# A change to a kernel

A Trainium2 kernel in raw Bass. Each change is traced through the code before it is run; then its result is given, and at the end why.

## The inputs

From the reference program:

~~~python
kernel_name = 'mk_xattn_ffn_d4_seqx_r8_f832e8'
~~~

The reference program's inputs, by name, type and shape:

~~~text
x: float32 [8, 256, 128]
ctx_768: float32 [8, 512, 96]
L0_xattn_Wq: float32 [128, 128]
L0_xattn_bq: float32 [128]
L0_xattn_Wk: float32 [96, 128]
L0_xattn_bk: float32 [128]
L0_xattn_Wv: float32 [96, 128]
L0_xattn_bv: float32 [128]
L0_xattn_Wo: float32 [128, 128]
L0_xattn_bo: float32 [128]
L0_xattn_ln_gamma: float32 [128]
L0_xattn_ln_beta: float32 [128]
L0_ffn_ln_g: float32 [128]
L0_ffn_ln_b: float32 [128]
L0_ffn_rW: float32 [128, 8]
L0_ffn_rb: float32 [8]
L0_ffn_W1: float32 [8, 128, 256]
L0_ffn_b1: float32 [8, 256]
L0_ffn_W2: float32 [8, 256, 128]
L0_ffn_b2: float32 [8, 128]
L1_xattn_W_d2v: float32 [128, 96]
L1_xattn_b_d2v: float32 [128]
L1_xattn_W_img: float32 [128, 128]
L1_xattn_b_img: float32 [128]
L1_xattn_W_txt: float32 [128, 128]
L1_xattn_b_txt: float32 [128]
L1_xattn_W_att0: float32 [64, 128]
L1_xattn_b_att0: float32 [64]
L1_xattn_W_att1: float32 [64, 128]
L1_xattn_b_att1: float32 [64]
L1_xattn_W_f1: float32 [512, 256]
L1_xattn_b_f1: float32 [512]
L1_xattn_W_f2: float32 [128, 512]
L1_xattn_b_f2: float32 [128]
L1_ffn_ln_g: float32 [128]
L1_ffn_ln_b: float32 [128]
L1_ffn_attn_w: float32 [128, 128]
L1_ffn_attn_b: float32 [128]
L1_ffn_gate_w: float32 [128, 8]
L1_ffn_w1: float32 [8, 128, 512]
L1_ffn_b1: float32 [8, 512]
L1_ffn_w2: float32 [8, 512, 128]
L1_ffn_b2: float32 [8, 128]
L1_ffn_next_w: float32 [128, 128]
L1_ffn_next_b: float32 [128]
L2_xattn_Wq: float32 [128, 512]
L2_xattn_Wk: float32 [96, 512]
L2_xattn_Wv: float32 [96, 512]
L2_xattn_Wo: float32 [512, 128]
L2_xattn_bo: float32 [128]
L2_ffn_W_Q: float32 [128, 128]
L2_ffn_W_K: float32 [128, 128]
L2_ffn_W_O: float32 [128, 128]
L2_ffn_W_inv: float32 [128, 128]
L2_ffn_V_fwd: float32 [8, 128, 64]
L2_ffn_W_fwd: float32 [8, 128, 64]
L2_ffn_U_fwd: float32 [8, 128, 64]
L2_ffn_b_fwd: float32 [8, 128]
L2_ffn_V_inv: float32 [8, 128, 64]
L2_ffn_W_inv_exp: float32 [8, 128, 64]
L2_ffn_U_inv: float32 [8, 128, 64]
L2_ffn_b_inv: float32 [8, 128]
L2_ffn_router_w1: float32 [128, 128]
L2_ffn_router_b1: float32 [128]
L2_ffn_router_w2: float32 [8, 128]
L2_ffn_router_b2: float32 [8]
L2_ffn_alpha_bi: float32 []
L2_ffn_expert_bias: float32 [8]
L3_xattn_Wq: float32 [128, 1024]
L3_xattn_Wk: float32 [96, 1024]
L3_xattn_Wv: float32 [96, 1024]
L3_xattn_Wo: float32 [1024, 128]
L3_xattn_bo: float32 [128]
L3_ffn_Wr: float32 [128, 8]
L3_ffn_br: float32 [8]
L3_ffn_W1: float32 [8, 128, 128]
L3_ffn_b1: float32 [8, 128]
L3_ffn_W2: float32 [8, 128, 128]
L3_ffn_b2: float32 [8, 128]
~~~

## The kernel

This version passes the check below. Parts that the changes do not touch are left out, as marked.

~~~python
from collections import namedtuple
from contextlib import ExitStack
import concourse.bass as bass
import numpy as np
from concourse import mybir
F32 = mybir.dt.float32
F32R = mybir.dt.float32r
BF16 = mybir.dt.bfloat16
I32 = mybir.dt.int32
ALU = mybir.AluOpType
ACT = mybir.ActivationFunctionType
AX = mybir.AxisListType
P = 128
B, T, D = 8, 256, 128
S, DC = 512, 96
# ... lines 16 to 41 left out
    def __init__(self, engine, sem, per_turn=0):
        self.engine, self.sem, self.per_turn = engine, sem, per_turn
# ... lines 44 to 83 left out
def wait(e, sem, count):
    if not isinstance(count, int) or count > 0:
        e.wait_ge(sem, count)
# ... lines 87 to 94 left out
class Front:
    def __init__(self, s, g, tile=None, tiles=TPB, twice=False):
# ... lines 97 to 112 left out
        self.z_turned = s.sem("z_turned")
# ... lines 114 to 138 left out
    def tensor(self, e, b, out):
# ... lines 140 to 142 left out
        last.then_inc(self.z_turned, 1)
class AllTiles:
# ... lines 145 to 148 left out
    def __init__(self, s, g, order=range(TILES), twice=False):
# ... lines 150 to 161 left out
        self.z_turned = s.sem("all_z_turned")
    def vector(self, e):
        done = 0
        def half_of(half):
            return range(half * self.HT, (half + 1) * self.HT)
        def source(norm, i):
            return self.outer[:, i, :] if norm else self.g.x[:, self.order[i], :]
        def statistics(norm, half):
            nonlocal done
            first = done
            for i in half_of(half):
                if norm:
                    e.wait_ge(self.outer_ready, i + 1)
                e.bn_stats(self.stats[:, i, :], source(norm, i)).then_inc(self.stats_ready, 1)
            for n, i in enumerate(half_of(half)):
                e.wait_ge(self.stats_ready, first + n + 1)
                if norm and n == 0:
                    e.wait_ge(self.rstd_ready, self.HALVES)
                e.bn_aggr(self.mv[:, i, :], self.stats[:, i, :]).then_inc(self.stats_ready, 1)
            done += 2 * self.HT
            e.wait_ge(self.stats_ready, done)
            h = half_of(half)
            e.tensor_scalar(self.var[:, h.start:h.stop], self.mv[:, h.start:h.stop, 1], EPS, None,
                            ALU.add).then_inc(self.var_ready, 1)
        def apply(norm, half):
            out, ready = (self.outer, self.outer_ready) if norm + 1 < self.norms else (self.z, self.z_ready)
            e.wait_ge(self.rstd_ready, self.HALVES * norm + half + 1)
            for i in half_of(half):
                e.tensor_scalar(out[:, i, :], source(norm, i), self.mv[:, i, 0:1], self.rstd[:, i:i + 1],
                                ALU.subtract, ALU.mult).then_inc(ready, 1)
        statistics(0, 0)
        statistics(0, 1)
        apply(0, 0)
        if self.norms == 1:
            apply(0, 1)
        else:
            apply(0, 1)
            statistics(1, 0)
            statistics(1, 1)
            apply(1, 0)
            apply(1, 1)
    def gpsimd(self, e):
        for n in range(self.HALVES * self.norms):
            tiles = slice(n % self.HALVES * self.HT, (n % self.HALVES + 1) * self.HT)
            if n >= self.HALVES:
                e.wait_ge(self.outer_ready, TILES)
            e.wait_ge(self.var_ready, n + 1)
            e.tensor_tensor(self.rstd[:, tiles], self.var[:, tiles], self.g.neg_half[:, tiles],
                            ALU.pow).then_inc(self.rstd_ready, 1)
    def tensor(self, e, n, out):
        e.wait_ge(self.z_ready, self.BANK * (n + 1))
        for i in range(self.BANK):
            last = e.transpose(out[:, i * P:(i + 1) * P], self.z[:, self.BANK * n + i, :], self.g.ident)
        last.then_inc(self.z_turned, 1)
class Ahead:
    def __init__(self, s, g, tiles):
        self.g, self.tiles = g, tiles
        self.stats = s.sb("ahead_stats", [P, tiles, 6])
        self.mv = s.sb("ahead_mean_var", [P, tiles, 2])
        self.var = s.sb("ahead_var_eps", [P, tiles])
        self.rstd = s.sb("ahead_rstd", [P, tiles])
        self.held = s.sb("ahead_held", [P, 1])
        self.z = s.sb("ahead_z", [P, tiles, D])
        self.x_counted = s.sem("ahead_x_counted")
        self.var_ready = s.sem("ahead_var_ready")
        self.rstd_ready = s.sem("ahead_rstd_ready")
        self.z_ready = s.sem("ahead_z_ready")
        self.z_turned = s.sem("ahead_z_turned")
        self.z_kept = s.sem("ahead_z_kept")
        self.z_lo_ready = s.sem("ahead_z_lo_ready")
    def statistics(self, e, n, x, updated, count):
        e.wait_ge(updated, count)
        e.memset(self.held[:, :], 0.0)
        for i in range(self.tiles):
            e.bn_stats(self.stats[:, i, :], x[i]).then_inc(self.x_counted, 1)
        e.wait_ge(self.x_counted, 2 * self.tiles * n + self.tiles)
        e.memset(self.held[:, :], 0.0)
        for i in range(self.tiles):
            e.bn_aggr(self.mv[:, i, :], self.stats[:, i, :]).then_inc(self.x_counted, 1)
        e.wait_ge(self.x_counted, 2 * self.tiles * n + 2 * self.tiles)
        e.tensor_scalar(self.var[:, :], self.mv[:, :, 1], EPS, None, ALU.add).then_inc(self.var_ready, 1)
    def gpsimd(self, e, n):
        e.wait_ge(self.var_ready, n + 1)
# ... lines 245 to 251 stand in the diff
    def tensor(self, e, n, out):
        e.wait_ge(self.z_ready, self.tiles * (n + 1))
        for i in range(self.tiles):
            last = e.transpose(out[:, i * P:(i + 1) * P], self.z[:, i, :], self.g.ident)
        last.then_inc(self.z_turned, 1)
    def keep(self, e, n, out, src):
        e.wait_ge(self.z_turned, n + 1)
        e.activation(out, src, ACT.Copy).then_inc(self.z_kept, 1)
    def low(self, e, n, out, src, high):
        e.wait_ge(self.z_kept, n + 1)
        e.tensor_tensor(out, src, high, ALU.subtract).then_inc(self.z_lo_ready, 1)
class SplitWeights:
    NAMES = ("2q", "2k", "2v", "3q", "3k", "3v")
    def __init__(self, s, g, a):
        self.g, self.a = g, a
        self.raw = {n: s.sb("raw_" + n, list(g.split[n][0].shape)) for n in self.NAMES}
        self.loaded = s.sem("raw_loaded")
        self.w_hi_ready = s.sem("w_hi_ready")
        self.w_lo_ready = s.sem("w_lo_ready")
    def sync(self, sp):
        for n in self.NAMES:
            sp.dma_start(self.raw[n][:, :], self.a[f"L{n[0]}_xattn_W{n[1]}"]).then_inc(self.loaded, 16)
    def gpsimd(self, e):
        e.wait_ge(self.loaded, 16 * len(self.NAMES))
        for n in self.NAMES:
            hi, lo = self.g.split[n]
            e.tensor_copy(hi[:, :], self.raw[n][:, :]).then_inc(self.w_hi_ready, 1)
        for i, n in enumerate(self.NAMES):
            hi, lo = self.g.split[n]
            e.wait_ge(self.w_hi_ready, i + 1)
            e.tensor_tensor(lo[:, :], self.raw[n][:, :], hi[:, :], ALU.subtract).then_inc(self.w_lo_ready, 1)
def load_stage(nc, g, a):
    with ExitStack() as ctx:
        s = Scope(nc, ctx, "load")
        rows = s.sb("ctx_rows", [P, B * KT, DC])
        turned = [s.ps(f"turned{i}") for i in range(2)]
        ctx_loaded = s.sem("ctx_loaded")
        const_loaded = s.sem("const_loaded")
        ctx_turned = s.sem("ctx_turned")
        ctx_kept = s.sem("ctx_kept")
        filled = s.sem("filled")
        block = s.block()
        @block.sync
        def _(sp):
            sp.dma_start(g.const[:, :], a["constants"]).then_inc(const_loaded, 16)
            sp.dma_start(rows[:, :, :].rearrange("p (b t) d -> p b (t d)", t=KT),
                         a["ctx_768"].rearrange("b (p t) d -> p b (t d)", t=KT)).then_inc(ctx_loaded, 16)
            sp.dma_start(g.x[:, :, :], a["x"].rearrange("b (i p) d -> p (b i) d", p=P)).then_inc(const_loaded, 16)
            for dst, src in g.loads_first:
                sp.dma_start(dst, src).then_inc(const_loaded, 16)
            sp.wait_ge(const_loaded, 16 * (2 + len(g.loads_first)))
        @block.gpsimd
        def _(e):
            e.memset(g.neg_half[:, :], -0.5).then_inc(filled, 1)
            e.memset(g.ones[:, :], 1.0).then_inc(filled, 1)
            e.memset(g.magic[:, :], MAGIC).then_inc(filled, 1)
            e.wait_ge(filled, 3)
            e.memset(g.ctxT[DC:DC + 1, :], 1.0).then_inc(filled, 1)
            e.wait_ge(filled, 4)
        @block.tensor
        def _(e):
            e.wait_ge(const_loaded, 16 * (2 + len(g.loads_first)))
            e.wait_ge(ctx_loaded, 16)
            for b in range(B):
                if b >= 2:
                    e.wait_ge(ctx_kept, b - 1)
                for t in range(KT):
                    last = e.transpose(turned[b % 2][0:DC, t * P:(t + 1) * P], rows[:, KT * b + t, :], g.ident)
                last.then_inc(ctx_turned, 1)
            e.wait_ge(ctx_kept, B - 1)
            e.transpose(turned[0][:, 0:g.vectors_used], g.vector_rows[0:g.vectors_used, :],
                        g.ident[0:g.vectors_used, 0:g.vectors_used]).then_inc(ctx_turned, 1)
        @block.scalar
        def _(e):
            for b in range(B):
                e.wait_ge(ctx_turned, b + 1)
                e.activation(g.ctxT[0:DC, b * S:(b + 1) * S], turned[b % 2][0:DC, :], ACT.Copy).then_inc(ctx_kept, 1)
            e.wait_ge(ctx_turned, B + 1)
            e.activation(g.vectors[:, 0:g.vectors_used], turned[0][:, 0:g.vectors_used], ACT.Copy).then_inc(ctx_kept, 1)
            e.wait_ge(ctx_kept, B + 1)
def l0_attention(nc, g, a):
# ... lines 333 to 336 left out
    with ExitStack() as ctx:
# ... lines 338 to 635 left out
        def _(e):
# ... lines 637 to 640 left out
            def keep_z(b):
                e.wait_ge(front.z_turned, b + 1)
# ... lines 643 to 834 left out
def l0_ffn(nc, g, a):
    HF = 256
    FT = HF // P
    CT = 4
    CHUNKS = TILES // CT
    with ExitStack() as outer:
# ... lines 841 to 846 left out
        with ExitStack() as ctx:
# ... lines 848 to 852 left out
            m = s.sems(["x_updated", "z_kept", "logits_ready", "logits_kept", "z_hi_ready", "z_lo_ready"])
# ... lines 854 to 861 left out
            def _(e):
                front.vector(e)
                for n in range(front.BANKS):
# ... lines 865 to 868 left out
                    e.tensor_tensor(z_lo[:, tokens], zT[:, tokens], z_hi[:, tokens], ALU.subtract).then_inc(m.z_lo_ready, 1)
                e.wait_ge(m.z_lo_ready, front.BANKS)
# ... lines 871 to 884 left out
            def _(e):
                for n in range(front.BANKS):
                    e.wait_ge(front.z_turned, n + 1)
# ... lines 888 to 1062 left out
def wide_attention(nc, g, name, HEADS, wq, wk, wv, wo, bo):
# ... lines 1064 to 1069 left out
    with ExitStack() as scope:
# ... lines 1071 to 1085 left out
        ahead = Ahead(s, g, TPB)
# ... lines 1087 to 1107 left out
        def _(e):
# ... lines 1109 to 1116 left out
            def turn(b, more):
                for c in range(C):
                    if c == 2 and not is_first(b):
                        ahead.gpsimd(e, b - 1)
# ... lines 1121 to 1130 left out
            ahead.gpsimd(e, B - 1)
        @block.tensor
        def _(e):
# ... lines 1134 to 1167 left out
            def turned(b, c, u):
# ... lines 1169 to 1171 left out
                if u == 0 and c == 2:
                    wait(e, ahead.z_kept, b)
# ... lines 1174 to 1194 left out
            def turn(b, more):
                first = is_first(b)
                for c in range(C):
# ... lines 1198 to 1225 left out
                    if c == 2 and not first:
                        e.wait_ge(m.pT_kept_dve, 2 * n)
                        ahead.tensor(e, b - 1, tps[0])
# ... lines 1229 to 1243 left out
            ahead.tensor(e, B - 1, tps[0])
        @block.scalar
        def _(e):
# ... lines 1247 to 1271 left out
            def keep_z(b):
                ahead.keep(e, b, g.zT[:, bass.ds(b * T, T)], tps[0][:, 0:T])
# ... lines 1274 to 1304 left out
        def _(e):
# ... lines 1306 to 1330 left out
            def ahead_statistics(b):
                ahead.statistics(e, b, tiles_of(b), m.x_updated, TPB * (b + 1))
# ... lines 1333 to 1337 left out
            def turn(b, more):
                first = is_first(b)
                for c in range(C):
# ... lines 1341 to 1348 left out
                    if c == 2 and not first:
                        ahead.apply(e, b - 1, tiles_of(b - 1))
# ... lines 1351 to 1372 left out
            ahead.apply(e, B - 1, tiles_of(B - 1))
# ... lines 1374 to 1377 left out
def l1_ffn(nc, g, a):
# ... lines 1379 to 1382 left out
    NT = PAIR * MB
    TURNS = E // PAIR
    W = MB * P
    with ExitStack() as outer:
# ... lines 1387 to 1398 left out
        with ExitStack() as ctx:
# ... lines 1400 to 1440 left out
            def _(e):
                for n in range(front.BANKS):
                    e.wait_ge(front.z_turned, n + 1)
# ... lines 1444 to 1446 left out
                                 bias=g.l1_lnb[:, 0:1]).then_inc(m.zT_ready, 1)
                    if n > 0:
                        keep_xa(e, n - 1)
                keep_xa(e, front.BANKS - 1)
                e.wait_ge(m.xaT_ready, front.BANKS)
        with ExitStack() as ctx:
            s = Scope(nc, ctx, "l1f_experts")
            h = s.sb("h", [P, PAIR, FT, W])
            yT = s.sb("yT", [P, NT * P])
            og = s.sb("og", [P, NT, D])
            hps = [s.ps(f"h{i}") for i in range(4)]
            yps = [s.ps(f"y{i}") for i in range(PAIR)]
            ops = s.ps("o")
            zps = s.ps("z")
            ahead = Ahead(s, g, NT)
            m = s.sems(["h_ready", "h_kept", "y_ready", "yT_ready", "o_ready", "og_ready", "x_updated"])
            x_e = g.x[:, :, :].rearrange("p (m e) d -> p e m d", e=E)
            HB = PAIR * FT // 2
            block = s.block()
            def tiles_of(u):
                return [x_e[:, bass.ds(PAIR * u + j, 1), k, :].squeeze(1) for k in range(MB) for j in range(PAIR)]
            def tokens_of(z, u):
                return z[:, :].rearrange("p (k r) -> p k r", k=MB)[:, :, bass.ds(u * PAIR * P, PAIR * P)]
            def two(ap):
                return ap.rearrange("p (k r) -> p k r", k=MB)
            def turns(e, turn):
                turn(0, False, True)
                with e.Fori(1, TURNS - 1) as u:
                    turn(u, True, True)
                turn(TURNS - 1, True, False)
            @block.sync
            def _(sp):
                with sp.Fori(1, TURNS) as u:
                    for j in range(PAIR):
                        sp.wait_ge(m.h_ready, HB * (u - 1) + FT // 2 * (j + 1))
                        load(sp, u, j, True)
                    for j in range(PAIR):
                        sp.wait_ge(m.y_ready, PAIR * (u - 1) + j + 1)
                        load(sp, u, j, False)
            @block.gpsimd
            def _(e):
                weights.gpsimd(e)
                ahead.gpsimd(e, 0)
                with e.Fori(1, TURNS) as u:
                    ahead.gpsimd(e, u)
                e.wait_ge(weights.w_lo_ready, len(weights.NAMES))
            @block.tensor
            def _(e):
                def hidden(u, j):
                    e.wait_ge(w1_loaded[j], 16 * u + 16)
                    for f in range(0, FT, 2):
                        n = (j * FT + f) // 2
                        wait(e, m.h_kept, PAIR * FT * (u - 1) + 2 * n + 2)
                        for k in range(2):
                            last = e.matmul(hps[n][:, k * W:(k + 1) * W], w1[:, j, (f + k) * P:(f + k + 1) * P],
                                            xaT[:, bass.ds(u * NT * P + j * W, W)], start=True, stop=True)
                        last.then_inc(m.h_ready, 1)
                def second(u, j):
                    e.wait_ge(w2_loaded[j], 16 * u + 16)
                    e.wait_ge(m.h_kept, PAIR * FT * u + FT * (j + 1))
                    wait(e, m.yT_ready, PAIR * (u - 1) + j + 1)
                    for f in range(FT):
                        last = e.matmul(yps[j][:, 0:W], w2[:, j, f, :], h[:, j, f, :], start=f == 0, stop=f == FT - 1)
                    last.then_inc(m.y_ready, 1)
                def next_layer(u):
                    e.wait_ge(m.yT_ready, PAIR * u + PAIR)
                    if isinstance(u, int):
                        wait(e, m.og_ready, u)
                    for i in range(NT):
                        e.matmul(ops[:, i * P:(i + 1) * P], yT[:, i * P:(i + 1) * P], g.l1_next_w[:, :], start=True, stop=False)
                        last = e.matmul(ops[:, i * P:(i + 1) * P], g.ones[0:1, 0:P], g.l1_next_b[:, :], start=False, stop=True)
                    last.then_inc(m.o_ready, 1)
                def turn(u, before, after):
                    second(u, 0)
                    if before:
                        next_layer(u - 1)
                    second(u, 1)
                    if after:
                        hidden(u + 1, 0)
                        hidden(u + 1, 1)
# ... lines 1527 to 1533 stand in the diff
                turns(e, turn)
                next_layer(TURNS - 1)
                turn_ahead(TURNS - 1)
            @block.scalar
            def _(e):
                def gelus(u, j):
                    for f in range(FT):
                        n = j * FT + f
                        e.wait_ge(m.h_ready, HB * u + n // 2 + 1)
                        wait(e, m.y_ready, PAIR * (u - 1) + j + 1)
                        e.activation(h[:, j, f, :], hps[n // 2][:, (n % 2) * W:(n % 2 + 1) * W], ACT.Gelu,
                                     bias=g.l1_b1[:, bass.ds((PAIR * u + j) * FT + f, 1)]).then_inc(m.h_kept, 1)
                def gelu_out(u):
                    e.wait_ge(m.o_ready, u + 1)
                    e.activation(og[:, :, :], ops[:, :].rearrange("p (i d) -> p i d", d=D), ACT.Gelu).then_inc(m.og_ready, 1)
                def turn(u, before, after):
                    if before:
                        gelu_out(u - 1)
                    if after:
                        gelus(u + 1, 0)
                        gelus(u + 1, 1)
                    if before:
                        keep_z(u - 1)
                def keep_z(u):
                    ahead.keep(e, u, tokens_of(g.z_hi, u), two(zps[:, :]))
                gelus(0, 0)
                gelus(0, 1)
                turns(e, turn)
                gelu_out(TURNS - 1)
                keep_z(TURNS - 1)
            @block.vector
            def _(e):
                def keep_y(u, j):
                    e.wait_ge(m.y_ready, PAIR * u + j + 1)
                    wait(e, m.o_ready, u)
                    e.tensor_scalar(yT[:, j * W:(j + 1) * W], yps[j][:, 0:W], g.l1_b2[:, bass.ds(PAIR * u + j, 1)], None,
                                    ALU.add).then_inc(m.yT_ready, 1)
                def update(u):
                    e.wait_ge(m.og_ready, u + 1)
                    for j in range(PAIR):
                        xs = x_e[:, bass.ds(PAIR * u + j, 1), :, :].squeeze(1)
                        e.tensor_tensor(xs, xs, og[:, j * MB:(j + 1) * MB, :], ALU.add).then_inc(m.x_updated, 1)
                def ahead_statistics(u):
                    ahead.statistics(e, u, tiles_of(u), m.x_updated, PAIR * (u + 1))
                    ahead.apply(e, u, tiles_of(u))
                def keep_z_low(u):
                    ahead.low(e, u, tokens_of(g.z_lo, u), two(zps[:, :]), tokens_of(g.z_hi, u))
                def turn(u, before, after):
                    keep_y(u, 0)
                    if before:
                        update(u - 1)
                    keep_y(u, 1)
                    if before:
                        ahead_statistics(u - 1)
                        keep_z_low(u - 1)
                turns(e, turn)
                update(TURNS - 1)
                ahead_statistics(TURNS - 1)
                keep_z_low(TURNS - 1)
def l2_ffn(nc, g, a):
    C = 4
    CT = 4
    W = CT * P
    TURNS = TILES // CT
    LO = 32
    with ExitStack() as outer:
        so = Scope(nc, outer, "l2f")
        qT = [so.sb(f"qT{r}", [P, N]) for r in range(2)]
        cum = [so.sb(f"cum{r}", [P, N]) for r in range(2)]
        wT = so.sb("wT", [P, 2, N], F32R)
        sel = so.sb("sel", [P, C * P], F32R)
        v_hi = [so.sb(f"v_hi{r}", [P, E * 64], F32R) for r in range(2)]
        v_lo = [so.sb(f"v_lo{r}", [P, E * 64], F32R) for r in range(2)]
        w_hi = [so.sb(f"w_hi{r}", [P, E * 64], F32R) for r in range(2)]
        w_lo = [so.sb(f"w_lo{r}", [P, E * 64], F32R) for r in range(2)]
        b_hi = [so.sb(f"b_hi{r}", [P, D], F32R) for r in range(2)]
        b_lo = [so.sb(f"b_lo{r}", [P, D], F32R) for r in range(2)]
        with ExitStack() as ctx:
            s = Scope(nc, ctx, "l2f_front")
            hT = [[s.sb(f"hT{r}{i}", [P, W]) for i in range(2)] for r in range(2)]
# ... lines 1614 to 1783 left out
                e.tensor_tensor(shifted[:, :, :], logits, bcast(red[:, 0, :].unsqueeze(2), full),
                                ALU.subtract).then_inc(m.shifted_ready, 1)
                e.wait_ge(m.ex_ready, 1)
                e.wait_ge(m.scale_ready, 2)
                then(e.tensor_reduce(red[:, 1, :], ex[:, :, :], AX.X, ALU.add))
                then(e.reciprocal(red[:, 2, :], red[:, 1, :]))
                then(e.tensor_tensor(red[:, 3, :], red[:, 2, :], scale[:, :], ALU.mult))
                then(e.tensor_tensor(w[:, :, :], ex[:, :, :], bcast(red[:, 3, :].unsqueeze(2), full), ALU.mult))
                halves = [w[:, r * TILES:(r + 1) * TILES, :] for r in range(2)]
                for r in range(2):
                    e.tensor_copy(w_st[r][:, :, 0:E], halves[r]).then_inc(m.w_st_ready, 1)
                for r in range(2):
                    e.wait_ge(m.w_st_ready, r + 1)
                    e.tensor_tensor(w_st[r][:, :, LO:LO + E], halves[r], w_st[r][:, :, 0:E], ALU.subtract).then_inc(m.w_st_ready, 1)
                for n in range(1, 2 * TURNS, 2):
                    keep_weights(e, n, m.wT_kept_dve)
                e.wait_ge(m.wT_kept_dve, TURNS)
                e.wait_ge(m.b_ready, 13)
        with ExitStack() as ctx:
            s = Scope(nc, ctx, "l2f_experts")
            q_hi = [s.sb(f"q_hi{r}", [P, W], F32R) for r in range(2)]
            q_lo = [s.sb(f"q_lo{r}", [P, W], F32R) for r in range(2)]
            c_hi = [s.sb(f"c_hi{r}", [P, W], F32R) for r in range(2)]
            c_lo = [s.sb(f"c_lo{r}", [P, W], F32R) for r in range(2)]
            xv = [g.zT[:, i * W:(i + 1) * W] for i in range(2)]
            xy = [g.zT[:, (2 + i) * W:(3 + i) * W] for i in range(2)]
            prod = [s.sb(f"prod{i}", [P, W]) for i in range(2)]
            oT = s.sb("oT", [P, W])
            xps = [s.ps(f"xv{i}") for i in range(2)]
            yps = [s.ps(f"yw{i}") for i in range(2)]
            wps = [s.ps(f"weights{i}") for i in range(2)]
            ops = s.ps("out")
            ups = s.ps("update")
            m = s.sems(["hi_ready", "lo_ready", "xv_ready", "xv_kept", "yw_ready", "xy_kept", "wb_ready", "prod_ready",
                        "prod_used", "o_ready", "oT_kept", "y_ready", "x_updated"])
            STEPS = 2 * C
            ahead = Ahead(s, g, CT)
            block = s.block()
            def tiles_of(u):
                return [g.x[:, bass.ds(CT * u + i, 1), :].squeeze(1) for i in range(CT)]
            def tokens_of(z, u):
                return z[:, bass.ds(u * W, W)]
            @block.gpsimd
            def _(e):
                ahead.gpsimd(e, 0)
                with e.Fori(1, TURNS) as u:
                    ahead.gpsimd(e, u)
            def turns(e, turn):
                turn(0, False, True)
                with e.Fori(1, TURNS - 1) as u:
                    turn(u, True, True)
                turn(TURNS - 1, True, False)
            @block.tensor
            def _(e):
                def products(u, n):
                    r, c = divmod(n, C)
                    if c == 0:
                        e.wait_ge(m.lo_ready, 4 * u + 2 * r + 2)
                    pair = slice(c * P, (c + 1) * P)
                    wait(e, m.xv_kept, STEPS * u + n - 1)
                    for k, (x, y) in enumerate(((v_hi, q_hi), (v_lo, q_hi), (v_hi, q_lo))):
                        last = e.matmul(xps[n % 2][:, :], x[r][:, pair], y[r][:, :], start=k == 0, stop=k == 2)
                    last.then_inc(m.xv_ready, 1)
                    wait(e, m.xy_kept, STEPS * u + n - 1)
                    for k, (x, y) in enumerate(((w_hi, c_hi), (w_lo, c_hi), (w_hi, c_lo))):
                        last = e.matmul(yps[n % 2][:, :], x[r][:, pair], y[r][:, :], start=k == 0, stop=k == 2)
                    last.then_inc(m.yw_ready, 1)
                    wait(e, m.prod_ready, STEPS * u + n - 1)
                    e.matmul(wps[n % 2][:, :], sel[:, pair], wT[:, r, bass.ds(u * W, W)], start=True, stop=True).then_inc(m.wb_ready, 1)
                def out(u, n):
                    r, c = divmod(n, C)
                    if n == 0:
                        wait(e, m.oT_kept, u)
                    e.wait_ge(m.prod_ready, STEPS * u + n + 1)
                    e.matmul(ops[:, :], g.l2_uT[r][:, c, :], prod[n % 2][:, :], start=n == 0, stop=False).then_inc(m.prod_used, 1)
                    if n == STEPS - 1:
                        for r in range(2):
                            for part in (b_hi, b_lo):
                                last = e.matmul(ops[:, :], part[r][:, :], wT[:, r, bass.ds(u * W, W)], start=False,
                                                stop=r == 1 and part is b_lo)
# ... lines 1864 to 1870 stand in the diff
                def turn(u, before, after):
                    for n in range(STEPS):
                        if n + 1 < STEPS:
                            products(u, n + 1)
                        elif after:
                            products(u + 1, 0)
                        out(u, n)
                        if n == 1 and before:
                            output(u - 1)
                        if n == 6 and before:
                            ahead.tensor(e, u - 1, ups)
                products(0, 0)
                turns(e, turn)
                output(TURNS - 1)
                ahead.tensor(e, TURNS - 1, ups)
            @block.scalar
            def _(e):
                def split(u, r):
                    wait(e, m.yw_ready, STEPS * (u - 1) + 4 * r + 4)
                    e.activation(q_hi[r][:, :], qT[r][:, bass.ds(u * W, W)], ACT.Copy).then_inc(m.hi_ready, 1)
                    e.activation(c_hi[r][:, :], cum[r][:, bass.ds(u * W, W)], ACT.Copy).then_inc(m.hi_ready, 1)
                def keep_xv(u, n):
                    e.wait_ge(m.xv_ready, STEPS * u + n + 1)
                    wait(e, m.xy_kept, STEPS * u + n - 1)
                    e.activation(xv[n % 2][:, :], xps[n % 2][:, :], ACT.Copy).then_inc(m.xv_kept, 1)
                def keep_o(u):
                    e.wait_ge(m.o_ready, u + 1)
                    e.activation(oT[:, :], ops[:, :], ACT.Copy).then_inc(m.oT_kept, 1)
                def turn(u, before, after):
                    for n in range(STEPS):
                        keep_xv(u, n)
                        if n == 0:
                            if before:
                                keep_o(u - 1)
                            split(u, 1)
                        if n == 4 and after:
                            split(u + 1, 0)
                        if n == 6 and before:
                            keep_z(u - 1)
                def keep_z(u):
                    ahead.keep(e, u, tokens_of(g.z_hi, u), ups[:, :])
                split(0, 0)
                turns(e, turn)
                keep_o(TURNS - 1)
                keep_z(TURNS - 1)
            @block.vector
            def _(e):
                def split(u, r):
                    e.wait_ge(m.hi_ready, 4 * u + 2 * r + 2)
                    e.tensor_tensor(q_lo[r][:, :], qT[r][:, bass.ds(u * W, W)], q_hi[r][:, :], ALU.subtract).then_inc(m.lo_ready, 1)
                    e.tensor_tensor(c_lo[r][:, :], cum[r][:, bass.ds(u * W, W)], c_hi[r][:, :], ALU.subtract).then_inc(m.lo_ready, 1)
                def multiply(u, n):
                    e.wait_ge(m.xv_kept, STEPS * u + n + 1)
                    e.wait_ge(m.yw_ready, STEPS * u + n + 1)
                    e.tensor_tensor(xy[n % 2][:, :], xv[n % 2][:, :], yps[n % 2][:, :], ALU.mult).then_inc(m.xy_kept, 1)
                    e.wait_ge(m.wb_ready, STEPS * u + n + 1)
                    e.wait_ge(m.xy_kept, STEPS * u + n + 1)
                    wait(e, m.prod_used, STEPS * u + n - 1)
                    e.tensor_tensor(prod[n % 2][:, :], xy[n % 2][:, :], wps[n % 2][:, :], ALU.mult).then_inc(m.prod_ready, 1)
                def update(u):
                    e.wait_ge(m.y_ready, u + 1)
                    xs = g.x[:, bass.ds(CT * u, CT), :]
                    e.tensor_tensor(xs, ups[:, :].rearrange("p (i d) -> p i d", d=D), xs, ALU.add).then_inc(m.x_updated, 1)
                def ahead_statistics(u):
                    ahead.statistics(e, u, tiles_of(u), m.x_updated, u + 1)
                def keep_z_low(u):
                    ahead.low(e, u, tokens_of(g.z_lo, u), ups[:, :], tokens_of(g.z_hi, u))
                def turn(u, before, after):
                    for n in range(STEPS):
                        multiply(u, n)
                        if n == 1:
                            split(u, 1)
                        if n == 3 and before:
                            update(u - 1)
                        if n == 4 and before:
                            ahead_statistics(u - 1)
                        if n == 5 and before:
                            ahead.apply(e, u - 1, tiles_of(u - 1))
                        if n == 7 and before:
                            keep_z_low(u - 1)
                        if n == 5 and after:
                            split(u + 1, 0)
                split(0, 0)
                turns(e, turn)
                update(TURNS - 1)
                ahead_statistics(TURNS - 1)
                ahead.apply(e, TURNS - 1, tiles_of(TURNS - 1))
                keep_z_low(TURNS - 1)
def l3_ffn(nc, g, a):
    K = 2
    with ExitStack() as outer:
        so = Scope(nc, outer, "l3f")
        index = so.sb("index", [K, B], I32)
        chosen = so.sb("chosen", [E, K, B])
        halves = so.sb("halves", [E, B])
        with ExitStack() as ctx:
# ... lines 1967 to 2262 left out
def l1_attention(nc, g, a):
    FT = 4
    INV_SQRT = 1.0 / np.sqrt(D)
    with ExitStack() as outer:
# ... lines 2267 to 2288 left out
        with ExitStack() as ctx:
# ... lines 2290 to 2305 left out
            def _(e):
                for n in range(front.BANKS):
                    e.wait_ge(front.z_turned, n + 1)
# ... lines 2309 to 2870 left out
~~~

## The check

Each version is built for the chip and then run in the instruction-level simulator with its race detector on. The run must end, and the outputs must be finite and agree with the reference within bounds. A version can fail by a data race, a semaphore race, a deadlock, NaN or inf, wrong values, a read of memory that it has not written, or a refusal by the build. The simulator fills memory that was never written with NaN and refuses most reads of bytes that still belong to an earlier tile.

## Change 1, to the kernel above

~~~diff
--- before.py
+++ after.py
@@ -245,7 +245,6 @@
         e.tensor_tensor(self.rstd[:, :], self.var[:, :], self.g.neg_half[:, 0:self.tiles], ALU.pow).then_inc(self.rstd_ready, 1)
     def apply(self, e, n, x):
         e.wait_ge(self.rstd_ready, n + 1)
-        wait(e, self.z_turned, n)
         for i in range(self.tiles):
             e.tensor_scalar(self.z[:, i, :], x[i], self.mv[:, i, 0:1], self.rstd[:, i:i + 1], ALU.subtract,
                             ALU.mult).then_inc(self.z_ready, 1)
@@ -1527,7 +1526,6 @@
                     if before:
                         turn_ahead(u - 1)
                 def turn_ahead(u):
-                    wait(e, ahead.z_lo_ready, u)
                     ahead.tensor(e, u, zps)
                 hidden(0, 0)
                 hidden(0, 1)
@@ -1864,7 +1862,6 @@
                         last.then_inc(m.o_ready, 1)
                 def output(u):
                     e.wait_ge(m.oT_kept, u + 1)
-                    wait(e, ahead.z_lo_ready, u)
                     for i in range(CT):
                         last = e.matmul(ups[:, i * P:(i + 1) * P], oT[:, i * P:(i + 1) * P], g.l2_woT[:, :], start=True, stop=True)
                     last.then_inc(m.y_ready, 1)
~~~

### Trace

1. The diff, hunk by hunk.
 - Hunk 1, `Ahead.apply`: removes `wait(e, self.z_turned, n)` ahead of the VectorE writes of SBUF `z`. It affects wide attention, `l1_ffn` and `l2_ffn`.
 - Hunk 2, `l1_ffn` `turn_ahead`: removes `wait(e, ahead.z_lo_ready, u)` ahead of the transposes into PSUM `zps`.
 - Hunk 3, `l2_ffn` `output`: removes `wait(e, ahead.z_lo_ready, u)` ahead of the matmuls into PSUM `ups`.
 Nothing is added, so there is no new operand and no space growth.

2. Hunk 1 in `l1_ffn`. Can apply(n) overwrite `z` while the transposes of n-1 still read it? VectorE runs `ahead_statistics(u - 1)`, which includes apply, and then `keep_z_low(u - 1)`. `low` waits `self.z_kept, n + 1`; ScalarE's `keep` raises that after `e.wait_ge(self.z_turned, n + 1)`. So apply(1) is issued after VectorE has waited for z_kept 1, which follows z_turned 1. A middle trip and the last call, after `turns`, have the same shape. The order holds through ScalarE.

3. Hunk 1 in `l2_ffn`. Apply(u-1) is at n == 5 and `keep_z_low(u - 1)` at n == 7 of the same turn. Apply(1) in turn 2 follows low(0) in turn 1. The final apply(3) follows low(2) in turn 3. The same chain closes it.

4. Hunk 1 in wide attention. The printed lines put `ahead.tensor(e, b - 1, tps[0])` at c == 2 of TensorE's turn b. Apply(b) needs rstd_ready b+1, hence var_ready, hence `m.x_updated` at TPB*(b+1). That update should need TensorE's output for batch b, issued after the transposes of b-1, and matmuls complete in program order. The update itself is left out, so this is only probable; no fault is visible.

5. Hunk 2. Who reads `zps` before transposes(u) overwrite it? ScalarE keep(u-1) and VectorE low(u-1). `ahead.tensor` still waits `self.z_ready, self.tiles * (n + 1)`. The last of those increments belongs to apply(u), issued on VectorE after low(u-1). For u = 1: low(0), then the next turn's statistics and apply(1), then z_ready 2*NT. The Trainium skill's PSUM page states that VectorE's queue is strict FIFO, and low(u-1) has itself waited for z_kept. The last trip, `turn_ahead(TURNS - 1)`, has the same order because `ahead_statistics(TURNS - 1)` follows the low(TURNS-2) of the final turn. Covered.

6. Hunk 3, numbers. N = 2048 tokens and P = 128 give 16 tiles; CT = 4, so TURNS = 4 and STEPS = 8. Turns: 0, then the loop at 1 and 2, then 3. `ups` holds the output of u, later transposes(u), which ScalarE keep(u) and VectorE low(u) read.

7. Hunk 3, middle trip. Output(1) runs in TensorE's turn 2 at n == 1, after `out(2, 1)`, which waits prod_ready 8*2+2 = 18. Increment 18 comes from multiply(2, 1). VectorE issued low(0) in turn 1 at n == 7, before multiply(2, 0). So output(1) follows low(0). Output(2) in turn 3 likewise waits prod_ready 26, after low(1) in turn 2. Output(0) has no predecessor in `ups`. The loop trips are ordered.

8. Hunk 3, last trip. Output(3) stands after `turns`, not at n == 1 of a next turn. TensorE's last VectorE wait is in `out(3, 7)`: prod_ready 32, from multiply(3, 7). In VectorE's turn 3 at n == 7, `multiply(u, n)` comes first and `keep_z_low(u - 1)`, that is low(2), comes after it. So prod_ready 32 does not cover low(2).

9. Does the remaining wait cover it? `e.wait_ge(m.oT_kept, u + 1)` asks for 4, from ScalarE's keep_o(3), which waits o_ready 4 from TensorE. ScalarE's order puts keep_z(2) earlier, so the ScalarE read of `ups` is safe. VectorE is not on that chain after multiply(3, 7). Low(2) waits z_kept 3 and then reads `ups[:, :]`; output(3) writes `ups[:, i * P:(i + 1) * P]`. The removed wait asked for z_lo_ready 3, exactly low(2)'s increment. Nothing now orders the pair.

10. Weighing. Hunks 1 and 2 appear redundant. Hunk 3 loses the only edge from low(2) to output(3), two engines on one PSUM bank. Low(2) would often finish first in time, so values may survive, but the missing order exists on every schedule and the race detector should report it. No cycle arises from removing waits. The forecast is a data race on `ups` at the end of `l2_ffn`.

Verdict before the run: it fails with a data race (chance of passing: 5 in 100).

### Result

The version failed with a data race.

~~~text
PsumBankConflict: PSUM bank conflict (core 0): PE WRITE(l2f_experts_update_ps) and the earlier DVE READ(l2f_experts_update_ps) both use PSUM bank 7, partitions 0-31, and nothing orders them: the earlier instruction is DVE instruction #1756 and engine PE is only synchronized with DVE instructions through #1755.
Prior Instruction I-9933 : DVE TensorTensor wait:S[l2f_experts_ahead_z_kept]>=3 out=[dt.float32r@z_lo_set+1024:[[2048, 128], [1, 512]]] in=[dt.float32@l2f_experts_update_ps_set:[[512, 128], [1, 512]], dt.float32r@z_hi_set+1024:[[2048, 128], [1, 512]]] op=AluOpType.subtract  update:S[l2f_experts_ahead_z_lo_ready]++1
Current Instruction I-9435 :  PE Matmult wait:S[l2f_experts_oT_kept]>=4 out=[dt.float32@l2f_experts_update_ps_set:[[512, 128], [1, 128]]] in=[dt.float32@w_l2_woT_set:[[128, 128], [1, 128]], dt.float32@l2f_experts_oT_set:[[512, 128], [1, 128]]] start_tensor_calc=True stop_tensor_calc=True tile_size=(128, 128) tile_position=(0, 0) 
~~~

## Trying a fix

Steps 8 and 9 found this fault: DVE #1756, waiting `z_kept` 3, is low(2); the matmul waiting `oT_kept` 4 is output(3). PE is synchronized only through #1755, multiply(3, 7). Only the call after `turns` needs `z_lo_ready` 3, so the wait goes there.

~~~diff
--- before.py
+++ after.py
@@ -1879,4 +1879,5 @@
                 products(0, 0)
                 turns(e, turn)
+                e.wait_ge(ahead.z_lo_ready, TURNS - 1)
                 output(TURNS - 1)
                 ahead.tensor(e, TURNS - 1, ups)
~~~

TensorE now waits for low(2) before output(3) writes `ups`. Low(2) needs only keep_z(2), which precedes both, so no cycle arises. The fourth increment of `z_lo_ready` follows the counted three on VectorE. Output(1) and output(2) keep the order through `prod_ready` 18 and 26. The remaining risk is hunk 1 in a later wide attention, whose left-out update likely orders the transposes. Chance of passing: 90 in 100.

The patched version passed the check.

The pass confirms that `z_lo_ready` at 3 before the last `output` closes the race, and that the simulator finds no fault behind it; the patched version was not run on a chip. The patch cures the fault and gives up one part of hunk 3, the wait on the last call; the other three calls stay without theirs. No run tested hunk 1 or 2 alone. The forecast for wide attention guessed at left-out lines.

## Why change 1 failed

Two engines that touch one PSUM bank and quadrant have to be ordered, reads included. The check enforces this, and the Trainium skill's PSUM page has simultaneous access raise an error with wrong data, so a chip is exposed whenever the two overlap; not run. Before the change, `wait(e, ahead.z_lo_ready, u)` in `output` supplied that order on every call with a predecessor in `ups`.

The trace in hindsight. Steps 8 and 9 decided it, and both hold.

Step 4 rested on left-out lines of wide attention. The patched version still lacks the wait in `apply` and the one in `turn_ahead`, so its pass settles for the simulator the doubt of step 4 and agrees with steps 2, 3 and 5. Step 10's remark that low(2) "would often finish first in time" is a guess: the message does call the DVE read the earlier one, but one run shows nothing about how often.

To carry over. When a wait is removed as redundant from a function called both inside a pipelined turn and again after the loop, check the call after the loop separately: the wait that covers it inside may be satisfied by an increment raised before the read it must follow.
